# A change to a kernel

A Trainium2 kernel in Tile. Each change is traced through the code before it is run; then its result is given, and at the end why.

## The inputs

From the reference program:

~~~python
kernel_name = 'mk_seq_postln_d2_jaxref_r8_9fad40'
~~~

The reference program's inputs, by name, type and shape:

~~~text
L0_attn_x: float32 [32, 256, 128]
L0_attn_Wq: float32 [128, 128]
L0_attn_Wk: float32 [128, 128]
L0_attn_Wv: float32 [128, 128]
L0_attn_Wp: float32 [128, 128]
L0_attn_bp: float32 [128]
L0_attn_rel_embed: float32 [256, 128]
L0_ffn_router_w: float32 [128, 14]
L0_ffn_rms_w: float32 [14, 128]
L0_ffn_w1: float32 [14, 128, 256]
L0_ffn_w2: float32 [14, 256, 128]
L0_ffn_rms_w_s: float32 [2, 128]
L0_ffn_w1_s: float32 [2, 128, 256]
L0_ffn_w2_s: float32 [2, 256, 128]
L1_attn_ln1_g: float32 [128]
L1_attn_ln1_b: float32 [128]
L1_attn_Wk: float32 [128, 128]
L1_attn_Wv: float32 [128, 128]
L1_attn_Wr: float32 [128, 128]
L1_attn_Wo: float32 [128, 128]
L1_attn_time_decay: float32 [128]
L1_attn_time_first: float32 [128]
L1_attn_mix_k: float32 [128]
L1_attn_mix_v: float32 [128]
L1_attn_mix_r: float32 [128]
L1_attn_ln2_g: float32 [128]
L1_attn_ln2_b: float32 [128]
L1_attn_Wfk: float32 [128, 512]
L1_attn_Wfv: float32 [512, 128]
L1_attn_Wfr: float32 [128, 128]
L1_ffn_ln1_w: float32 [128]
L1_ffn_ln1_b: float32 [128]
L1_ffn_in_proj_w: float32 [384, 128]
L1_ffn_in_proj_b: float32 [384]
L1_ffn_out_proj_w: float32 [128, 128]
L1_ffn_out_proj_b: float32 [128]
L1_ffn_ln2_w: float32 [128]
L1_ffn_ln2_b: float32 [128]
L1_ffn_router_w: float32 [8, 128]
L1_ffn_w1: float32 [8, 128, 256]
L1_ffn_w2: float32 [8, 256, 128]
~~~

## The kernel

This version passes the check below. Parts that the changes do not touch are left out, as marked.

~~~python
import math
from contextlib import ExitStack
import concourse.bass as bass
import concourse.tile as tile
from concourse import mybir
from concourse.masks import make_identity
F32 = mybir.dt.float32
AF = mybir.ActivationFunctionType
ALU = mybir.AluOpType
AX = mybir.AxisListType
PSUM = bass.MemoryType.PSUM
P = 128
# ... lines 13 to 23 left out
class Kernel:
# ... lines 25 to 244 left out
    def rel_attention(self):
        nc, tc = self.nc, self.tc
        U = OCT * NH
        with ExitStack() as ctx:
# ... lines 249 to 502 left out
            def finish(o):
# ... lines 504 to 508 left out
                if o == 1:
                    while OCT - 1 not in prepared:
# ... lines 511 to 535 left out
            def background(n):
                while n > 0 and work:
                    steps = work.pop(0)
                    try:
                        next(steps)
# ... lines 541 to 546 left out
            with tc.manual_schedule(engines={mybir.EngineType.PE}):
                weighed = None
                for u in range(U + 2):
# ... lines 550 to 569 left out
                    if s is not None:
# ... lines 571 to 573 left out
                        for steps in sends * 2:
                            next(steps, None)
# ... lines 576 to 718 left out
        before = ps_pool.tile([P, T, e], F32, tag=tag, name="ps_before")
        nc.tensor.matmul(before, tri, both, start=True, stop=True)
# ... lines 721 to 777 left out
    ):
# ... lines 779 to 784 left out
        def load():
            g = next(numbers, None)
# ... lines 787 to 851 left out
        def run(ahead=None):
            while len(loaded) < 3:
# ... lines 854 to 940 left out
    def moe0(self):
# ... lines 942 to 949 left out
        def collect(i):
            o, n = i // 2, NT // 2
            first = n * (i % 2)
            x, t0 = self.X[o], NT * (o % 2)
            def add(k, t, y):
                nc.vector.scalar_tensor_tensor(
                    x[:, t, :], y, gate[k][:, NT * o + t : NT * o + t + 1],
                    x[:, t, :], ALU.mult, ALU.add,
                )
            waiting = []
            y = big("y")
            for u in range(n):
                t = first + u
                here = []
                for k in range(2):
                    self.gather(
                        y[:, 2 * u + k], self.slots0[o // 2][1],
                        wheres[o // 2][:, k, t0 + t : t0 + t + 1], o < 2,
                    )
                    here.append((k, t, y[:, 2 * u + k]))
                for w in waiting:
                    add(*w)
                waiting = here
                yield
            for w in waiting:
                add(*w)
            xs, ts = x[:, first : first + n], slice(n * i, n * (i + 1))
            self.again(self.scale1[:, ts], *self.norm_tiles(xs, xs, n, o < 2), n)
            yield
        with ExitStack() as ctx:
            wp = ctx.enter_context(tc.tile_pool(name="m_w", bufs=1))
            work = ctx.enter_context(tc.tile_pool(name="m_2", bufs=2))
            ps_t = ctx.enter_context(tc.tile_pool(name="m_t", bufs=3, space=PSUM))
            ps_h = ctx.enter_context(tc.tile_pool(name="m_h", bufs=3, space=PSUM))
            ps_y = ctx.enter_context(tc.tile_pool(name="m_y", bufs=2, space=PSUM))
            w = wp.tile([P, E, 512], F32, tag="w", name="w")
            w1 = wp.tile([P, 2, 256], F32, tag="w1", name="w1")
            w2 = wp.tile([P, 2, 2, D], F32, tag="w2", name="w2")
            for e in range(2):
                nc.sync.dma_start(out=w1[:, e, :], in_=ins["L0_ffn_w1_s"][e])
                nc.sync.dma_start(
                    out=w2[:, e], in_=ins["L0_ffn_w2_s"][e].rearrange("(k p) d -> p k d", p=P)
                )
                nc.gpsimd.tensor_scalar(
                    w1[:, e, :], w1[:, e, :], self.rms[:, 14 + e : 15 + e], None, ALU.mult
                )
            def load_routed():
                for e in range(E):
                    nc.sync.dma_start(out=w[:, e, 0:256], in_=ins["L0_ffn_w1"][e])
                    nc.sync.dma_start(
                        out=w[:, e, 256:512].rearrange("p (k d) -> p k d", d=D),
                        in_=ins["L0_ffn_w2"][e].rearrange("(k p) d -> p k d", p=P),
                    )
                    nc.gpsimd.tensor_scalar(
                        w[:, e, 0:256], w[:, e, 0:256], self.rms[:, e : e + 1], None, ALU.mult
                    )
            xhts = {}
            def turn(o):
                xh = big(f"xh{o}")
                r = self.rms0[:, NT * o : NT * (o + 1)]
                nc.gpsimd.tensor_mul(xh, self.X[o], bc(r.unsqueeze(2), [P, NT, D]))
                xht = xhts[o] = work.tile([P, NT, P], F32, tag="xht", name="xht")
                self.transposes(ps_t, "t", xh, lambda t0, ps: self.copy(xht[:, t0 : t0 + 4], ps))
            def shared(o, tiles=range(0, NT, 4)):
                for t0 in tiles:
                    for _ in self.experts(
                        (ps_h, ps_y, work),
                        xhts[o][:, t0 : t0 + 4].rearrange("p t n -> p (t n)"),
                        self.X[o][:, t0 : t0 + 4], None, w1, w2, 0, 2, AF.Silu,
                    ):
                        pass
            def routed(a):
                put, copy = ((nc.vector.tensor_copy, self.copy), (nc.scalar.copy, nc.scalar.copy))[a]
                with tc.manual_schedule(engines={mybir.EngineType.PE}):
                    self.sorted_experts(
                        (ps_t, ps_h, ps_y, work), *self.slots0[a], self.expert0[a], w, E,
                        AF.Silu, put, copy, (nc.vector, nc.scalar)[a], sent=self.sent0[a],
                    )[1]()
            turn(0)
            shared(0, (0, 4))
            for _ in self.route0(
                3, work, lambda: work.tile([P, 4, P], F32, tag="sxt", name="rxt"), ps_t, "t"
            ):
                pass
            consts = self.slot_constants(self.tiles(wp), E)
            for _ in self.slots0_of(1, consts, self.tiles(wp), ps_t, "t"):
                pass
            turn(1)
            for _ in self.send0(1, work):
                pass
            shared(0, (8, 12))
            load_routed()
            turn(2)
            shared(1)
            turn(3)
# ... lines 1045 to 1055 stand in the diff
        with ExitStack() as ctx:
            wp = ctx.enter_context(tc.tile_pool(name="r_w", bufs=1))
            two = ctx.enter_context(tc.tile_pool(name="r_2", bufs=2))
            ps_t = ctx.enter_context(tc.tile_pool(name="r_t", bufs=2, space=PSUM))
            ps_m = ctx.enter_context(tc.tile_pool(name="r_m", bufs=4, space=PSUM))
            ps_o = ctx.enter_context(tc.tile_pool(name="r_o", bufs=2, space=PSUM))
            c, m = self.r_cols, self.r_mats
            wfk, wo, wfv = m["Wfk"], m["Wo"], self.wfv
            ew = wp.tile([P, UB, N], F32, tag="ew", name="ew")
            nc.vector.tensor_copy(ew, bc(c["time_decay"].unsqueeze(2), [P, UB, N]))
            nc.vector.memset(ew[:, :, 0:1], 0.0)
            nt = {}
            for n in ("xn", "yn"):
# ... lines 1069 to 1075 stand in the diff
                def put(t0, ps):
                    u = t0 // 2
                    nc.scalar.activation(
                        out[:, u : u + 2, 1:],
                        ps.rearrange("p (b f) t -> p b (f t)", f=2), AF.Identity,
                        bias=b, scale=g,
                    )
                self.transposes(ps_t, "t", h, put)
                return out
            def tokens(i):
                u0 = UT * (i % 2)
                return self.X[i // 2][:, u0 : u0 + UT]
            flat = lambda t: t.rearrange("p b n -> p (b n)")
            class Unit:
                pass
            units = []
            for i in range(B // UB):
                q = Unit()
                q.i, q.x = i, tokens(i)
                units.append(q)
            def scaled(q):
                q.h = two.tile([P, UT, D], F32, tag="ln1", name="ln_h1", bufs=1)
                for t in range(UT):
                    s0 = UT * q.i + t
                    nc.scalar.mul(q.h[:, t, :], q.x[:, t, :], self.scale1[:, s0 : s0 + 1])
            def enter(q):
                q.xn = turned(q.i, "xn", q.h, c["ln1_g"], c["ln1_b"])
            def mixdot(q, n, u):
                ps = ps_m.tile([P, 2, N], F32, tag="m", name="ps_m")
                now, before = self.mixed[n]
                nc.tensor.matmul(ps, now, q.xn[:, u : u + 2, 1:], start=True, stop=False)
                nc.tensor.matmul(ps, before, q.xn[:, u : u + 2, 0:N], start=False, stop=True)
                return ps
            def time_mix(q):
                ek = two.tile([P, UB, N], F32, tag="ek", name="ek")
                ekv = two.tile([P, UB, N], F32, tag="ekv", name="ekv")
                rr = two.tile([P, UB, N], F32, tag="rr", name="rr")
                for u in range(0, UB, 2):
                    ps = mixdot(q, "k", u)
                    nc.scalar.activation(ek[:, u : u + 2, 1:], ps[:, :, 1:], AF.Exp)
                    nc.scalar.activation(
                        ek[:, u : u + 2, 0:1], ps[:, :, 0:1], AF.Exp, bias=c["time_first"]
                    )
                sb = two.tile([P, UB, N], F32, tag="sb", name="sb")
                nc.vector.tensor_tensor_scan(flat(sb), flat(ew), flat(ek), 0.0, ALU.mult, ALU.add)
                nc.vector.tensor_scalar(sb, sb, 1e-8, None, ALU.add)
                nc.vector.reciprocal(sb, sb)
                for u in range(0, UB, 2):
                    ps = mixdot(q, "v", u)
                    nc.vector.tensor_tensor(
                        ekv[:, u : u + 2, :], ek[:, u : u + 2, :], ps, ALU.mult
                    )
                for u in range(0, UB, 2):
                    ps = mixdot(q, "r", u)
                    nc.scalar.activation(rr[:, u : u + 2, :], ps, AF.Tanh, scale=0.5)
                sa = q.sa = two.tile([P, UB, N], F32, tag="sa", name="sa")
                nc.vector.tensor_tensor_scan(
                    flat(sa), flat(ew), flat(ekv), 0.0, ALU.mult, ALU.add
                )
                nc.vector.scalar_tensor_tensor(sa, rr, 1.0, sa, ALU.add, ALU.mult)
                nc.vector.tensor_tensor(sa, sa, sb, ALU.mult)
            def leave(q):
                y = q.y = two.tile([P, UT, D], F32, tag="y", name="y")
                for t0 in range(0, UT, 4):
                    ps = ps_o.tile([P, 4, D], F32, tag="o", name="ps_o")
                    for t in range(4):
                        b, f = divmod(t0 + t, 2)
                        nc.tensor.matmul(
                            ps[:, t, :], q.sa[:, b, P * f : P * (f + 1)], wo,
                            start=True, stop=True,
                        )
                    nc.vector.tensor_tensor(
                        y[:, t0 : t0 + 4], q.x[:, t0 : t0 + 4], ps, ALU.add
                    )
                q.mv, q.r = self.statistics(y, UT)
            def second_norm(q):
                h = two.tile([P, UT, D], F32, tag="ln2", name="ln_h2", bufs=1)
                self.apply(h, q.y, UT, q.mv, q.r)
                yn = q.yn = turned(q.i, "yn", h, c["ln2_g"], c["ln2_b"])
                q.ys = two.tile([P, UB, N], F32, tag="ys", name="ys")
                for u in range(0, UB, 2):
                    nc.gpsimd.tensor_add(
                        q.ys[:, u : u + 2], yn[:, u : u + 2, 1:], yn[:, u : u + 2, 0:N]
                    )
            def channel_mix(q):
                x, yn, ys = q.x, q.yn, q.ys
                nc.gpsimd.tensor_add(x, x, q.y)
                gate = two.tile([P, UT, D], F32, tag="gate", name="gate")
                for t0 in range(0, UT, 4):
                    ps = ps_o.tile([P, 4, D], F32, tag="o", name="ps_rr")
                    for t in range(4):
                        b, f = divmod(t0 + t, 2)
                        nc.tensor.matmul(
                            ps[:, t, :], yn[:, b, 1 + P * f : 1 + P * (f + 1)], m["Wfr"],
                            start=True, stop=True,
                        )
                    nc.scalar.activation(gate[:, t0 : t0 + 4], ps, AF.Tanh, scale=0.5)
                kks = []
                for u in range(0, UB, 2):
                    kk = two.tile([P, 4, 512], F32, tag="kk", name="kk")
                    for k in range(4):
                        ps = ps_m.tile([P, 2, N], F32, tag="m", name="ps_kk")
                        nc.tensor.matmul(
                            ps, wfk[:, P * k : P * (k + 1)], ys[:, u : u + 2, :],
                            start=True, stop=True,
                        )
                        nc.scalar.activation(
                            kk[:, k, :], ps.rearrange("p b t -> p (b t)"), AF.Relu
                        )
                        nc.scalar.activation(kk[:, k, :], kk[:, k, :], AF.Square)
                    kks.append(kk)
                for t0, kk in zip((0, 4), kks):
                    ps = ps_o.tile([P, 4, D], F32, tag="o", name="ps_f")
                    for t in range(4):
                        for k in range(4):
                            nc.tensor.matmul(
                                ps[:, t, :], kk[:, k, P * t : P * (t + 1)], wfv[:, k, :],
                                start=(k == 0), stop=(k == 3),
                            )
                    g4, x4 = gate[:, t0 : t0 + 4], x[:, t0 : t0 + 4]
                    nc.vector.scalar_tensor_tensor(g4, g4, 1.0, ps, ALU.add, ALU.mult)
                    nc.vector.tensor_tensor(x4, x4, g4, ALU.add)
                self.again(
                    self.scale2[:, UT * i : UT * (i + 1)], *self.norm_tiles(x, x, UT), UT
# ... lines 1200 to 1206 stand in the diff
                enter(units[0])
# ... lines 1208 to 1214 stand in the diff
                    if i + 1 < len(units):
                        time_mix(units[i + 1])
                    if i + 2 < len(units):
                        scaled(units[i + 2])
                    second_norm(q)
                    if i + 2 < len(units):
                        enter(units[i + 2])
                    late(3)
                    channel_mix(q)
                    late(3)
                    if i + 1 < len(units):
                        leave(units[i + 1])
        self.late_ctx.close()
    def seq_attention(self):
        nc, tc, ins = self.nc, self.tc, self.ins
        S = 32
        GP = 16
        full = [P, GP, 4, S]
        keep = self.ctx.enter_context(tc.tile_pool(name="keep", bufs=1))
        self.w1w2 = keep.tile([P, 8, 512], F32, tag="w1w2", name="w1w2")
        for e in range(8):
            nc.sync.dma_start(out=self.w1w2[:, e, 0:256], in_=ins["L1_ffn_w1"][e])
            nc.sync.dma_start(
                out=self.w1w2[:, e, 256:512].rearrange("p (k d) -> p k d", d=D),
                in_=ins["L1_ffn_w2"][e].rearrange("(k p) d -> p k d", p=P),
            )
        self.out_bias = keep.tile([1, D], F32, tag="out_bias", name="out_bias")
        nc.sync.dma_start(
            out=self.out_bias, in_=ins["L1_ffn_out_proj_b"].rearrange("(o c) -> o c", o=1)
        )
        self.ones_row = keep.tile([1, P], F32, tag="ones_row", name="ones_row")
        nc.gpsimd.memset(self.ones_row, 1.0)
        self.irev8 = self.iota_rev(8)
        self.slot_consts = self.slot_constants(self.tiles(keep), 8)
        self.chunks = [
            self.chunk(keep, 0, 0, range(OCT)), self.chunk(keep, 1, 1, range(OCT - 1)),
            self.chunk(keep, 2, 1, range(OCT - 1, OCT)),
        ]
        self.at = [keep.tile([P, P, S], F32, tag=f"at{hf}", name=f"at{hf}") for hf in range(2)]
        with ExitStack() as ctx:
            wp = ctx.enter_context(tc.tile_pool(name="s_w", bufs=1))
            one = ctx.enter_context(tc.tile_pool(name="s_1", bufs=1))
            two = ctx.enter_context(tc.tile_pool(name="s_2", bufs=2))
            ps_a = ctx.enter_context(tc.tile_pool(name="s_a", bufs=2, space=PSUM))
            ps_s = ctx.enter_context(tc.tile_pool(name="s_s", bufs=4, space=PSUM))
            ps_v = ctx.enter_context(tc.tile_pool(name="s_v", bufs=2, space=PSUM))
            mask = self.causal("mask32", S, -1e30, wp)
            mq = wp.tile([P, 4], F32, tag="mq", name="mq")
            nc.vector.tensor_reduce(
                mq, self.m16.rearrange("p (a b) -> p b a", b=4), AX.X, ALU.add
            )
            vts = []
            for i in range(2):
                vt = wp.tile([P, 4, 16, 4, HD + 1], F32, tag=f"vt{i}", name=f"vt{i}")
                nc.gpsimd.memset(vt.rearrange("p n h j d -> p (n h j d)"), 0.0)
                for j in range(4):
                    nc.gpsimd.memset(
                        vt[32 * j : 32 * j + 32, :, :, j, HD].rearrange("p n h -> p (n h)"), 1.0
                    )
                vts.append(vt)
            mqb = wp.tile([P, 4], F32, tag="mqb", name="mqb")
            nc.vector.tensor_scalar(mqb, mq, self.f_bias[:, 1:2], None, ALU.mult)
            c = self.f_cols
            wv = self.in_proj[:, 2 * P : 3 * P]
            def normed(hf, o):
                ht = self.at[hf]
                x = self.X[o].rearrange("p (b f) c -> p b f c", f=2)[:, :, hf, :]
                scale = self.scale2[:, NT * o : NT * (o + 1)].rearrange("p (b f) -> p b f", f=2)
                h = two.tile([P, OB, D], F32, tag="lnh", name="lnh")
                nc.gpsimd.tensor_mul(h, x, bc(scale[:, :, hf].unsqueeze(2), [P, OB, D]))
                for t0 in range(0, OB, 4):
                    ps = ps_a.tile([P, 4, P], F32, tag="a", name="ps_h")
                    for t in range(4):
                        nc.tensor.transpose(ps[:, t, :], h[:, t0 + t, :], self.ident)
                    s0 = OB * o + t0
                    self.affine(
                        ht[:, :, s0 : s0 + 4].rearrange("p n s -> p s n"),
                        ps, c["ln1_w"], c["ln1_b"],
                    )
            class Group:
# ... lines 1295 to 1391 left out
            with tc.manual_schedule(engines={mybir.EngineType.PE}):
                for o in range(OCT):
                    normed(0, o)
                for i in range(-2, len(todo) + 2):
# ... lines 1396 to 1400 left out
                    if i > half + 1:
                        next(steps, None)
# ... lines 1403 to 1410 left out
                    if i > half:
                        if next(steps, None) is None:
                            with tc.issue_after(last_sub.ins):
                                next(sends, None)
# ... lines 1415 to 1510 left out
    def sending(self, q, tiles):
        done, todo = q.sent, list(range(q.T))
        while todo:
# ... lines 1514 to 1565 left out
    def moe1(self):
        nc, tc = self.nc, self.tc
        with ExitStack() as ctx:
# ... lines 1569 to 1587 left out
            def take(steps, n=1):
                return [next(steps, None) for _ in range(n)][-1]
# ... lines 1590 to 1677 left out
~~~

## The check

Each version is built for the chip and then run in the instruction-level simulator with its race detector on. The run must end, and the outputs must be finite and agree with the reference within bounds. A version can fail by a data race, a semaphore race, a deadlock, NaN or inf, wrong values, a read of memory that it has not written, or a refusal by the build. The simulator fills memory that was never written with NaN and refuses most reads of bytes that still belong to an earlier tile. Tile gives a tile its slot at its first write; tiles of one tag take their slots in the order in which the code first writes them, while other ready work may be reordered; a deadlock over slots is found when the kernel is built. The race detector takes semaphore waits and drains, with what follows from them, as order. Queue order serves between TensorE's matmuls and transposes, except in the row-tile case below; on another engine it does not order a compute instruction's write after an earlier compute instruction's read, whatever the distance. It also counts as data races, when nothing orders them, two engines on one PSUM bank and 32-partition quadrant, reads included; two matmuls from different row tiles of one tiling mode into one bank and quadrant; and two Pool instructions in which different Q7 cores both read or both write the same 16 partitions, the cores being counted from each operand's start partition. A wait on an engine's compute instruction covers its earlier compute instructions. Most reads of SBUF or PSUM bytes last written under another tensor's name are refused, padding included.

## Change 1, to the kernel above

~~~diff
--- before.py
+++ after.py
@@ -1045,11 +1045,11 @@
             shared(2)
             shared(3)
             routed(0)
-            for i in range(4):
+            for i in range(2):
                 for _ in collect(i):
                     pass
             routed(1)
-        self.late = [collect(i) for i in range(4, 8)]
+        self.late = [collect(i) for i in range(2, 8)]
     def rwkv(self):
         nc, tc = self.nc, self.tc
         UB, UT = 4, 8
@@ -1069,7 +1069,7 @@
                 nt[n] = []
                 for i in range(2):
                     t = wp.tile([P, UB, N + 1], F32, tag=f"{n}{i}", name=f"{n}{i}")
-                    nc.gpsimd.memset(t[:, :, 0:1], 0.0)
+                    nc.vector.memset(t[:, :, 0:1], 0.0)
                     nt[n].append(t)
             def turned(i, which, h, g, b):
                 out = nt[which][i % 2]
@@ -1200,7 +1200,7 @@
                 )
             def late(n):
                 for _ in range(n):
-                    if self.late and next(self.late[0], "end") == "end":
+                    while self.late and next(self.late[0], "end") == "end":
                         self.late.pop(0)
             with tc.manual_schedule(engines={mybir.EngineType.PE, mybir.EngineType.Pool}):
                 scaled(units[0])
@@ -1208,7 +1208,7 @@
                 time_mix(units[0])
                 scaled(units[1])
                 enter(units[1])
-                late(3)
+                late(9)
                 leave(units[0])
                 for i, q in enumerate(units):
                     late(3)
~~~

### Trace

1. The hunks, in order:
   - moe0: eager `collect(i)` shrinks from `range(4)` to `range(2)`, and `self.late` grows to `range(2, 8)`. This touches `X[1]`, `scale1[:, 16:32]`, `slots0[0][1]`, `wheres[0]`, `gate` and `big("y")`.
   - rwkv: the memset of column 0 of the `xn`/`yn` tiles (four [128, 4, N+1] tiles) goes from Pool to Vector.
   - `late`: `if` becomes `while`.
   - Before `leave(units[0])`, `late(3)` becomes `late(9)`.

2. Size of one generator. `shared(0, (0, 4))` and `shared(0, (8, 12))` cover one X tile, and `u0 = UT * (i % 2)` with UT = 8 splits it in two, so NT = 16 and n = 8. The loop `for u in range(n)` yields 8 times. The ninth `next` runs the last `add`s and `self.again(self.scale1[:, ts], ...)`, then yields. A tenth `next` returns "end". So `collect(i)` is complete in the code after 9 advances.

3. Does `while` spin or skip? A live generator yields None, which differs from "end", so the loop stops after one real advance. An exhausted one returns "end", is popped, and the next generator is advanced once. With an empty list the test `self.late` is false. Each count in `late(n)` is now exactly one useful step, where the old form spent ten per collect.

4. Does each unit see its collected tokens? `tokens(i)` takes `X[i // 2]` columns 8*(i%2) to +8, the same slice as `xs` in `collect(i)`. `scaled` reads `scale1` columns 8i to 8i+7, the same as `ts`. Units 0 and 1 are collected eagerly in moe0. For unit j ≥ 2, `collect(j)` needs 9(j-1) advances before `scaled(units[j])` in trip j-2.
   - `late(9)` gives 9, and the first `late(3)` of trip 0 makes 12. Unit 2 needs 9.
   - Trip 1: 9 + 9 + 3 = 21. Unit 3 needs 18.
   - Trip 2: 30 against 27.
   - Trip 3: 39 against 36.
   - Trip 5: 57 against 54, the last one.

   The margin is three steps throughout. The total is 9 + 72 = 81 against 54, so nothing is left at `late_ctx.close()`.

5. Could Tile's tracking lose the order? The writes to X and `scale1` stand earlier in code than `nc.scalar.mul(q.h[:, t, :], q.x[:, t, :], ...)`, so the dependencies are read-after-write and get semaphores. Until trip 0's `scaled(units[2])`, units 0 and 1 touch only `X[0]`. `channel_mix` changes only its own slice. `shared(1)` changed `X[1]` earlier in code, before either position of the collect, and addition to the same slice stays ordered.

6. Is the table still valid later? `collect(2)` and `collect(3)` use o = 1, hence `self.slots0[0][1]`, written by `routed(0)`. `routed(1)` now runs before these gathers and is given `*self.slots0[1]`, a separate entry. Whether the two entries have separate storage, and how long `wheres[0]` lives, stands in left-out lines. The printed code does read `slots0[1]` and `wheres[1]` from late collects, and indexes both pairs alike. Nothing printed shows an overlap or a closed pool.

7. Flag `o < 2`. It is true for collects 2 and 3, so that variant of `gather` and `norm_tiles` now runs inside rwkv's manual Pool schedule. Their bodies are left out. The arguments remain the same live buffers as far as printed.

8. Slot cycle on `y`? Pool order is fixed. The first gather of `collect(j+1)` may wait for the adds of `collect(j)`. Those are Vector instructions needing only earlier gathers, X and `gate`, and they stand earlier in code. `waiting` is flushed in step 9, before step 10 writes a new `y`, so the Pool queue never waits on something behind it. Starting the next collect sooner after a finished one changes only the distance. The fixed PE order starts after `time_mix(units[0])`, which needs nothing from late work.

9. The memset. Vector may write fp32 SBUF, and `t[:, :, 0:1]` is 4-byte aligned with 128 partitions. The activation writes `out[:, u:u+2, 1:]`, disjoint bytes. The readers are the matmul on `q.xn[:, u:u+2, 0:N]` and Pool's `yn[:, u:u+2, 0:N]`. Both now cross engines from Vector, and Tile emits that wait from the access history. The memset precedes them in code, so column 0 is never NaN. Pool formerly needed no cross-engine wait for `ys`; now it gets one, with no cycle, since the memset depends only on work that stands earlier in code.

10. Weighing. The riskiest new access is `scaled(units[2])` reading `X[1]` and `scale1[:, 16:24]`; `late(9)` closes it, since the ninth advance runs `self.again`. Without the `while`, the pops would cost a step each, and unit 5 would have only 48 calls against 49 at trip 3's counterpart.

11. Correction to step 10's aside: with `if`, unit j needs 10(j-2) + 9 calls against 12 + 9(j-2), so unit 5 would have 39 against 39 and unit 6 would have 48 against 49. The `while` removes that. The remaining doubt is the unseen lifetime of `wheres[0]` and of the first slot table, and the flagged helper variants. The forecast is a pass.

Verdict before the run: it passes the check (chance of passing: 82 in 100).

### Result

The version passed the check. It also gave the right result on a Trainium2 chip.

## Why change 1 passed

A near version read memory that it had not written, or went out of bounds:

~~~text
RuntimeError: Attempt to read data for sbuf tensor scale1_96 (id: 19) accessed memory that's uninitialized
~~~

From that version to this one:

~~~diff
--- before.py
+++ after.py
@@ -1201,5 +1201,5 @@
             def late(n):
                 for _ in range(n):
-                    if self.late and next(self.late[0], "end") == "end":
+                    while self.late and next(self.late[0], "end") == "end":
                         self.late.pop(0)
             with tc.manual_schedule(engines={mybir.EngineType.PE, mybir.EngineType.Pool}):
~~~

The easiest place to break is `scaled(units[i + 2])`, which reads columns of `scale1` that only the ninth advance of `collect` writes, through `self.again`. The code decides this by a count. Each collect yields eight times in its loop and once after `again`, and a tenth `next` only returns "end". `late(9)` plus the first `late(3)` gives 12 calls before unit 2 is scaled, and each trip adds 9.

With `while`, the "end" is popped and the next generator advances within the same count. Unit j then needs 9(j-1) advances against 12 + 9(j-2), a margin of three every time, up to 57 against 54 for unit 7.

With `if`, each exhausted generator costs a count. The need becomes 10(j-2) + 9: unit 5 just fits at 39 against 39, and unit 6 has 48 against 49. Its `again` is then traced after its reader, so no dependency can order it first. The near version's message names `scale1_96` as uninitialized. It prints no columns, so `scale1[:, 48:56]` is the likely place.

The kernel before the change also had `if`, but it collected units 0 to 3 in advance. Unit 7 then had 51 calls against 39.

The trace in hindsight. Steps 4 and 11 decided it: the 9-advance count with `while`, and the 48 against 49 shortfall with `if`, which matches the near version's message.

Step 10 is false in "unit 5 would have only 48 calls against 49": that is unit 6, in trip 4; step 11 corrects it. Step 8 is false in "The fixed PE order starts after `time_mix(units[0])`": the `with tc.manual_schedule` block opens before `scaled(units[0])`. Step 9 is false in "Pool formerly needed no cross-engine wait for `ys`": `yn[:, u : u + 2, 1:]` is written by `nc.scalar.activation`, so Pool already depended on Scalar.

Steps 6 and 7 rested on left-out lines: the storage of `slots0` and `wheres`, and the `o < 2` helper variants. The pass settles those doubts for this version, and the chip run also gave the right result.

To carry over. When generator work is moved from an eager loop to counted calls of `late`, count the calls before each consumer's read, including the one that an exhausted generator consumes, up to the last unit, since a loss of one per generator shows only in later trips.
